# A change to a kernel

A Trainium2 kernel in raw Bass. Each change is traced through the code before it is run; then its result is given, and at the end why.

## The inputs

From the reference program:

~~~python
kernel_name = 'mk_dlrm_tower_d1_rec_r8_1ddd2b'
~~~

The reference program's inputs, by name, type and shape:

~~~text
dense_ctx: float32 [512, 16]
ids: int32 [512, 39]
tbl_0: float32 [1000, 16]
tbl_1: float32 [1250, 16]
tbl_2: float32 [1250, 16]
tbl_3: float32 [12500, 16]
tbl_4: float32 [125000, 16]
tbl_5: float32 [12500, 16]
tbl_6: float32 [1250, 16]
tbl_7: float32 [125000, 16]
tbl_8: float32 [1250, 16]
tbl_9: float32 [12500, 16]
tbl_10: float32 [1000, 16]
tbl_11: float32 [12500, 16]
tbl_12: float32 [1250, 16]
tbl_13: float32 [12500, 16]
tbl_14: float32 [1250, 16]
tbl_15: float32 [12500, 16]
tbl_16: float32 [125000, 16]
tbl_17: float32 [12500, 16]
tbl_18: float32 [125000, 16]
tbl_19: float32 [12500, 16]
tbl_20: float32 [125000, 16]
tbl_21: float32 [1000, 16]
tbl_22: float32 [12500, 16]
tbl_23: float32 [12500, 16]
tbl_24: float32 [1250, 16]
tbl_25: float32 [1000, 16]
tbl_26: float32 [125000, 16]
tbl_27: float32 [1250, 16]
tbl_28: float32 [125000, 16]
tbl_29: float32 [12500, 16]
tbl_30: float32 [1000, 16]
tbl_31: float32 [1250, 16]
tbl_32: float32 [1000, 16]
tbl_33: float32 [1250, 16]
tbl_34: float32 [125000, 16]
tbl_35: float32 [1000, 16]
tbl_36: float32 [1000, 16]
tbl_37: float32 [1250, 16]
tbl_38: float32 [1250, 16]
W_top1: float32 [400, 512]
b_top1: float32 [512]
W_top2: float32 [512, 256]
b_top2: float32 [256]
W_top3: float32 [256, 1]
L0_rec_f0: float32 [1521, 128]
L0_rec_f1: float32 [4992, 128]
L0_rec_f2: float32 [4992, 128]
~~~

## The kernel

This version passes the check below.

~~~python
import concourse.bass as bass
from concourse import mybir
from contextlib import ExitStack
F0, D, MAPS = 39, 16, 128
B, CB, SB = 512, 32, 8
CHUNKS = B // CB
COLS = CB * D
SUBS = CB // SB
BT, PER_BT = 128, 128 // CB
PAIR, PAIRS = 2 * CB, B // (2 * CB)
PARTS = 3
FQ, XQ = (F0 + 3) // 4, 32
FH, XH = 2 * FQ, 2 * XQ
SHIFTS = (F0 + 1) // 2
T0 = (SHIFTS + 2) // 3
T0_ROWS = [min(3, SHIFTS - 3 * t) * F0 for t in range(T0)]
FG = (F0 + 3) // 4
GG = MAPS // 32
H1, H2 = 512, 256
GROUPS = 5
HALVES = SUBS * GROUPS
V_FIELDS = [(8 * i, 8 * i + 4) for i in range(GROUPS)]
A_FIELDS = [(8 * i + 4, min(8 * i + 8, F0)) for i in range(GROUPS)]
LAST_A = A_FIELDS[-1][1] - A_FIELDS[-1][0]
MACS = 1 + 4 * (GROUPS - 2)
SCALED = GROUPS + 1
TAIL = 5
W1_PIECES = [(0, 4), (4, 8), (8, 10)]
GATHER_AT, GATHER_STEPS = 3, 21
SHIFT_BUFS = 4
Z0_AT = (2, 4, 7, 9, 12, 14, 15)
X1_AT = tuple(h + 1 for h in Z0_AT)
X1_HI_AT, X1_LO_AT, SUM0_AT = 17, 18, 19
XC_AT = 13
OUT2_AT = range(11, 27)
H1_AT, H1_ACT_AT = range(27, 27 + H1 // 128), 31
H2_AT, H2_ACT_AT = range(32, 32 + H2 // 128), 34
Y_AT = 35
S_AT = ((1, 4, 6, 9), (10, 12, 14, 17), (2, 6, 11, 17), (2, 6, 11, 17))
SPLIT_AT = (5, 8, 10, 13)
X0_TURN_AT = (15, 17)
SEL_A = 0
SEL_B = SEL_A + 3 * F0
SEL_F = SEL_B + T0 * 3 * F0
SEL_3 = SEL_F + FG * 128
IDB = SEL_3 + F0 + 1
SEL_COLS = IDB + 128
def s_at(k):
    return [[h + i for h in S_AT[k % PER_BT]] for i in range(2)]
def mac_count(tile, i, j):
    return MACS * tile + (1 if i == 0 else 1 + 4 * (i - 1) + j + 1)
def shifts_in(n):
    return sum(T0_ROWS[m % T0] // F0 for m in range(n % SHIFT_BUFS, n + 1, SHIFT_BUFS))
SHIFTS_IN_BLOCK = PER_BT * SHIFTS // SHIFT_BUFS
def group_before(tile, i, back):
    return (tile, i - back) if i >= back else (tile - 1, i - back + GROUPS)
def dlrm_tower(nc, dense_t, ids, table_rows, first_ids, first_table_rows, tables, w0a, w0b, w1, w2, wt1, wt1d,
               wt2, wt3, bt1, bt2, sel, eye_mask, x1_dram, y):
    fp32, bf16, f32r, i32 = mybir.dt.float32, mybir.dt.bfloat16, mybir.dt.float32r, mybir.dt.int32
    ALU, ACT, AX = mybir.AluOpType, mybir.ActivationFunctionType, mybir.AxisListType
    with ExitStack() as ctx:
        def sb(name, shape, dt=fp32):
            return ctx.enter_context(nc.sbuf_tensor(name, shape, dt))
        def bank(name):
            return ctx.enter_context(nc.psum_tensor(name, [128, 512], fp32))
        def sem(name):
            return ctx.enter_context(nc.semaphore(name))
        sel_sb = sb("sel_sb", [128, SEL_COLS], bf16)
        sel_a = sel_sb[:, SEL_A:SEL_A + 3 * F0]
        eye_sb = sb("eye_sb", [128, 128 + SB])
        mask = eye_sb[:, 128:128 + SB]
        w0_sb = sb("w0_sb", [3 * F0, T0, MAPS])
        w1_hi = sb("w1_hi", [128, 4 * FG, MAPS], f32r)
        w1_lo = sb("w1_lo", [128, 4 * FG, MAPS], f32r)
        w2_sb = sb("w2_sb", [128, F0, MAPS])
        wt1_sb = sb("wt1_sb", [128, 3, H1])
        wt1d_sb = sb("wt1d_sb", [D, H1])
        wt2_sb = sb("wt2_sb", [128, H1 // 128, H2])
        wt3_sb = sb("wt3_sb", [128, H2 // 128])
        bt1_sb = sb("bt1_sb", [128, H1 // 128])
        bt2_sb = sb("bt2_sb", [128, H2 // 128])
        dense_sb = sb("dense_sb", [D, B])
        ids_sb = sb("ids_sb", [128, PAIRS, FH], i32)
        table_rows_sb = sb("table_rows_sb", [128, 1, FH], i32)
        ids_now = sb("ids_now", [128, 1, FH], i32)
        first_ids_sb = sb("first_ids_sb", [128, 2, FQ], i32)
        first_table_rows_sb = sb("first_table_rows_sb", [128, 1, FQ], i32)
        e_first = sb("e_first", [128, 2, FQ, D])
        e_sb = sb("e_sb", [128, FH, D])
        e_rest = sb("e_rest", [128, D, FH])
        e_parts = sb("e_parts", [128, D, XH], bf16)
        x0t = sb("x0t", [128, 4, COLS], bf16)
        x0c = sb("x0c", [128, 4, SUBS, F0 + 1])
        a_sb = sb("a_sb", [3 * F0, COLS])
        b_sb = sb("b_sb", [3 * F0, SHIFT_BUFS, COLS])
        z0_sb = sb("z0_sb", [3 * F0, 2, COLS])
        z_first = sb("z_first", [3 * F0, T0, COLS])
        w0_raw = sb("w0_raw", [3 * F0, 2, T0, MAPS])
        x1_hi = sb("x1_hi", [128, 2, COLS], f32r)
        x1_lo = sb("x1_lo", [128, 2, COLS], f32r)
        scaled = sb("scaled", [128, 2, SCALED, 4, MAPS])
        sums = sb("sums", [128, 2, 4, MAPS])
        pace = sb("pace", [128, 1, FH], i32)
        x2t = sb("x2t", [128, 2, SUBS, MAPS])
        diag_sb = sb("diag_sb", [128, 2, SB, F0 + 1])
        s_sb = sb("s_sb", [128, 4 * FG, BT])
        out0 = sb("out0", [128, B])
        out2 = sb("out2", [128, BT])
        h1_sb = sb("h1_sb", [128, H1 // 128, BT])
        h2_sb = sb("h2_sb", [128, H2 // 128, BT])
        y_sb = sb("y_sb", [1, B])
        v_ps = [bank("v_ps0"), bank("v_ps1")]
        a_ps = [bank("a_ps0"), bank("a_ps1")]
        pair_ps = bank("pair_ps")
        x1_ps = bank("x1_ps")
        turn_ps = bank("turn_ps")
        s_ps = bank("s_ps")
        first_banks = [pair_ps, s_ps]
        w1_banks = v_ps + a_ps
        consts_in = sem("consts_in")
        first_ids_in = sem("first_ids_in")
        ids_in = sem("ids_in")
        w0_in = sem("w0_in")
        w1_in = [sem(f"w1_in{p}") for p in range(len(W1_PIECES))]
        late_in = sem("late_in")
        first_ids_moved = sem("first_ids_moved")
        first_in = [sem("first_in0"), sem("first_in1")]
        first_step = sem("first_step")
        first_split = sem("first_split")
        ids_moved = sem("ids_moved")
        e_in = sem("e_in")
        e_step = sem("e_step")
        e_split = sem("e_split")
        turned = sem("turned")
        x0t_ready = sem("x0t_ready")
        x0c_done = sem("x0c_done")
        x0c_ready = sem("x0c_ready")
        w0_ready = sem("w0_ready")
        w1_turned = sem("w1_turned")
        w1_hi_ready = sem("w1_hi_ready")
        w1_lo_ready = sem("w1_lo_ready")
        pads_ready = sem("pads_ready")
        a_done = sem("a_done")
        a_ready = sem("a_ready")
        pair_done = sem("pair_done")
        b_in = [sem(f"b_in{b}") for b in range(SHIFT_BUFS)]
        z0_ready = sem("z0_ready")
        x1_step = sem("x1_step")
        x1_hi_ready = sem("x1_hi_ready")
        x1_lo_ready = sem("x1_lo_ready")
        sum0_done = sem("sum0_done")
        v_done = sem("v_done")
        a_group_done = sem("a_group_done")
        macs = sem("macs")
        scaled_ready = sem("scaled_ready")
        tail_step = sem("tail_step")
        x2t_ready = sem("x2t_ready")
        diag_ready = sem("diag_ready")
        s_done = sem("s_done")
        s_ready = sem("s_ready")
        out2_done = sem("out2_done")
        out2_ready = sem("out2_ready")
        h1_done = sem("h1_done")
        h1_ready = sem("h1_ready")
        h2_done = sem("h2_done")
        h2_ready = sem("h2_ready")
        y_done = sem("y_done")
        y_ready = sem("y_ready")
        y_stored = sem("y_stored")
        def parts_of(e, part):
            return e[:, :, :].rearrange("p d (u r) -> p d u r", u=2)[:, :, :, FQ * part:min(FQ * (part + 1), XQ)]
        LATE = 8
        def exists(t, k):
            return not isinstance(t, int) or 0 <= 4 * t + k < CHUNKS
        def slots(eng, one, first=None, second=None):
            one(0, -2)
            if first:
                first()
            one(0, -1)
            if second:
                second()
            for k in range(PER_BT + 1):
                one(0, k)
            with eng.Fori(1, B // BT - 1) as t:
                for k in range(1, PER_BT + 1):
                    one(t, k)
            for k in range(1, PER_BT + 1):
                one(B // BT - 1, k)
            one(B // BT, 1)
        def mlp_step(t, k, h):
            if k == PER_BT:
                return t, h
            if k == 1 and (not isinstance(t, int) or t > 0):
                return t - 1, HALVES + h
            return None, None
        def tile_of(t, k, s):
            return SUBS * 4 * t + SUBS * k + s
        block = ctx.enter_context(nc.Block())
        @block.sync
        def _(sp):
            sp.dma_start(first_ids_sb[:, :, :], first_ids).then_inc(first_ids_in, 16)
            sp.dma_start(first_table_rows_sb[:, :, :], first_table_rows).then_inc(first_ids_in, 16)
            sp.dma_start(sel_sb[:, 0:SEL_F], sel.bitcast(bf16)[:, 0:SEL_F]).then_inc(consts_in, 16)
            sp.dma_start(sel_sb[:, SEL_3:SEL_COLS], sel.bitcast(bf16)[:, SEL_3:SEL_COLS]).then_inc(consts_in, 16)
            sp.dma_start(eye_sb[:, :], eye_mask).then_inc(consts_in, 16)
            sp.dma_start(w0_raw[:, 0, :, :], w0a).then_inc(w0_in, 16)
            sp.dma_start(w0_raw[:, 1, :, :], w0b).then_inc(w0_in, 16)
            sp.dma_start(ids_sb[:, :, :], ids).then_inc(ids_in, 16)
            sp.dma_start(table_rows_sb[:, :, :], table_rows).then_inc(ids_in, 16)
            sp.wait_ge(first_in[0], 16 * FQ)
            for p, (lo, hi) in enumerate(W1_PIECES):
                sp.dma_start(s_sb[:, GG * lo:GG * hi, :], w1[:, GG * lo:GG * hi, :]).then_inc(w1_in[p], 16)
            sp.wait_ge(first_in[1], 16 * FQ)
            sp.dma_start(w2_sb[:, :, :], w2).then_inc(late_in, 16)
            sp.dma_start(wt1_sb[:, :, :], wt1).then_inc(late_in, 16)
            sp.dma_start(wt1d_sb[:, :], wt1d).then_inc(late_in, 16)
            sp.dma_start(wt2_sb[:, :, :], wt2).then_inc(late_in, 16)
            sp.dma_start(wt3_sb[:, :], wt3).then_inc(late_in, 16)
            sp.dma_start(bt1_sb[:, :], bt1).then_inc(late_in, 16)
            sp.dma_start(bt2_sb[:, :], bt2).then_inc(late_in, 16)
            sp.dma_start(dense_sb[:, :], dense_t).then_inc(late_in, 16)
            def slot(t, k):
                if k < 0 or not exists(t, k + 1):
                    return
                for q, rows in enumerate(T0_ROWS):
                    n = T0 * k + q
                    if q == 0:
                        sp.wait_ge(a_ready, 4 * t + k + 2)
                    if q >= SHIFT_BUFS:
                        sp.wait_ge(z0_ready, T0 * 4 * t + n + T0 - SHIFT_BUFS + 1)
                    for s in range(rows // F0):
                        at = 3 * q + s
                        sp.dma_start(b_sb[F0 * s:F0 * (s + 1), n % SHIFT_BUFS, :],
                                     a_sb[at:at + F0, :]).then_inc(b_in[n % SHIFT_BUFS], 16)
            slots(sp, slot)
            sp.wait_ge(y_ready, B // BT)
            sp.dma_start(y, y_sb[:, :]).then_inc(y_stored, 16)
            sp.wait_ge(y_stored, 16)
        @block.gpsimd
        def _(pool):
            nc.gpsimd.memset(e_sb[:, FH - 1, :], 0.0).then_inc(pads_ready, 1)
            nc.gpsimd.memset(e_first[:, :, FQ - 1, :], 0.0).then_inc(pads_ready, 1)
            nc.gpsimd.memset(parts_of(e_parts, PARTS), 0.0).then_inc(pads_ready, 1)
            nc.gpsimd.memset(x0c[:, :, :, F0:F0 + 1], 1.0).then_inc(pads_ready, 1)
            pool.wait_ge(first_ids_in, 32)
            nc.gpsimd.tensor_tensor(first_ids_sb[:, :, :], first_ids_sb[:, :, :],
                                    first_table_rows_sb[:, :, :].broadcast_to([128, 2, FQ]),
                                    ALU.add).then_inc(first_ids_moved, 1)
            pool.wait_ge(pads_ready, 4)
            pool.wait_ge(first_ids_moved, 1)
            for n in range(2):
                for i in range(FQ):
                    rows = 128 if 3 * FQ + i < F0 else 3 * XQ
                    pool.indirect_dma_start(
                        out=e_first[0:rows, n, i, :], out_offset=None, in_=tables,
                        in_offset=bass.IndirectOffsetOnAxis(ap=first_ids_sb[0:rows, n, i:i + 1], axis=0))\
                        .then_inc(first_in[n], 16)
            pool.wait_ge(ids_in, 32)
            pool.wait_ge(consts_in, 48)
            def gather(pair, step):
                if step == 0:
                    if not isinstance(pair, int) or pair > 1:
                        pool.wait_ge(e_split, pair - 1)
                    nc.gpsimd.tensor_tensor(ids_now[:, :, :], ids_sb[:, bass.ds(pair, 1), :],
                                            table_rows_sb[:, :, :], ALU.add).then_inc(ids_moved, 1)
                    return
                for i in range(FH * (step - 1) // (GATHER_STEPS - 1), FH * step // (GATHER_STEPS - 1)):
                    rows = 128 if FH + i < F0 else XH
                    pool.indirect_dma_start(
                        out=e_sb[0:rows, i, :], out_offset=None, in_=tables,
                        in_offset=bass.IndirectOffsetOnAxis(ap=ids_now[0:rows, 0, i:i + 1], axis=0)).then_inc(e_in, 16)
            def slot(t, k):
                diag_at, copy_at = s_at(k)
                for h in range(HALVES):
                    if k % 2 == 1 and h == GATHER_AT + 1 and exists(t, k + 3):
                        pool.wait_ge(ids_moved, 2 * t + (k + 3) // 2)
                    if h in diag_at and exists(t, k - 1):
                        s = diag_at.index(h)
                        before = tile_of(t, k - 1, s)
                        pool.wait_ge(x0c_ready, 4 * t + k)
                        if not isinstance(t, int) or before >= 2:
                            pool.wait_ge(s_done, before - 1)
                        nc.gpsimd.tensor_tensor(
                            diag_sb[:, s % 2, :, :],
                            x0c[:, (k - 1) % 4, s:s + 1, :].broadcast_to([128, SB, F0 + 1]),
                            mask.rearrange("p (b a) -> p b a", a=1).broadcast_to([128, SB, F0 + 1]),
                            ALU.mult).then_inc(diag_ready, 1)
                    if k % 2 == 1 and h == GATHER_AT + 1 and exists(t, k + 3):
                        nc.gpsimd.tensor_tensor(pace[:, :, :], table_rows_sb[:, :, :], table_rows_sb[:, :, :],
                                                ALU.add)
                    if k % 2 == 1 and h >= GATHER_AT and exists(t, k + 3):
                        gather(2 * t + (k + 3) // 2, h - GATHER_AT)
                    step = h + HALVES - GATHER_AT
                    if k % 2 == 0 and k > -2 and step < GATHER_STEPS and exists(t, k + 2):
                        gather(2 * t + (k + 2) // 2, step)
            slots(pool, slot)
        @block.scalar
        def _(act):
            def turn_out(n):
                act.wait_ge(turned, n + 1)
                nc.scalar.activation(x0t[:, n, :].rearrange("p (s d b) -> p d s b", s=SUBS, d=D),
                                     turn_ps[:, :].rearrange("p (d s b) -> p d s b", d=D, s=SUBS),
                                     ACT.Copy).then_inc(x0t_ready, 1)
            def round_w1(p):
                lo, hi = W1_PIECES[p]
                for r in range(4):
                    act.wait_ge(w1_turned, 4 * p + r + 1)
                    nc.scalar.activation(w1_hi[:, 4 * lo + r:4 * hi:4, :],
                                         w1_banks[r][:, 0:(hi - lo) * MAPS].rearrange("p (i m) -> p i m", m=MAPS),
                                         ACT.Copy).then_inc(w1_hi_ready, 1)
            turn_out(0)
            def scale(t, k, s, bank, fields, to):
                lo, hi = fields
                for j in range(hi - lo):
                    last = nc.scalar.activation(scaled[:, s % 2, to, j, :], bank[:, j * MAPS:(j + 1) * MAPS],
                                                ACT.Copy, scale=x0c[:, k % 4, s, lo + j:lo + j + 1])
                last.then_inc(scaled_ready, 1)
            def slot(t, k):
                diag_at, copy_at = s_at(k)
                for h in range(HALVES):
                    tile, step = mlp_step(t, k, h)
                    if h in copy_at and exists(t, k - 1):
                        s = copy_at.index(h)
                        act.wait_ge(s_done, tile_of(t, k - 1, s) + 1)
                        at = (k - 1) % PER_BT * CB + s * SB
                        nc.scalar.activation(s_sb[:, 0:F0 + 1, at:at + SB].rearrange("p f b -> p b f"),
                                             s_ps[:, 0:SB * (F0 + 1)].rearrange("p (b f) -> p b f", b=SB),
                                             ACT.Copy).then_inc(s_ready, 1)
                    if h == XC_AT + 1 and exists(t, k + 1):
                        act.wait_ge(x0c_done, 4 * t + k + 2)
                        if not isinstance(t, int) or 4 * t + k + 1 >= 4:
                            act.wait_ge(diag_ready, tile_of(t, k - 2, 0))
                            act.wait_ge(x2t_ready, tile_of(t, k - 2, 0))
                        nc.scalar.activation(x0c[:, (k + 1) % 4, :, 0:F0],
                                             turn_ps[:, 0:SUBS * F0].rearrange("p (s f) -> p s f", s=SUBS),
                                             ACT.Copy).then_inc(x0c_ready, 1)
                    if h == X1_HI_AT and exists(t, k + 1):
                        act.wait_ge(x1_step, T0 * (4 * t + k + 2))
                        nc.scalar.activation(x1_hi[:, (k + 1) % 2, :], x1_ps[:, :], ACT.Copy).then_inc(x1_hi_ready, 1)
                    if k % 2 == 0 and k > -2 and h - 1 in X0_TURN_AT and exists(t, k + 2):
                        part = X0_TURN_AT.index(h - 1)
                        act.wait_ge(turned, 4 * t + k + 2 + part + 1)
                        for q in range(2):
                            last = nc.scalar.activation(
                                x0t[:, (k + 2 + q) % 4, :].rearrange("p (s d b) -> p d s b", s=SUBS, d=D)
                                [:, D // 2 * part:D // 2 * (part + 1), :, :],
                                turn_ps[:, :].rearrange("p (d q s b) -> p d q s b", d=D // 2, q=2, s=SUBS)
                                [:, :, q, :, :], ACT.Copy)
                        last.then_inc(x0t_ready, 1)
                    if h == HALVES - 1 and k == -1:
                        turn_out(1)
                    if h == HALVES - 1 and exists(t, k + 2):
                        act.wait_ge(a_done, 4 * t + k + 3)
                        nc.scalar.activation(a_sb[:, :], pair_ps[0:3 * F0, :], ACT.Copy).then_inc(a_ready, 1)
                    if step == OUT2_AT[-1] + 1:
                        act.wait_ge(out2_done, tile + 1)
                        nc.scalar.activation(out2[:, :], s_ps[:, 0:BT], ACT.Copy).then_inc(out2_ready, 1)
                    if step == H1_ACT_AT:
                        act.wait_ge(late_in, 16 * LATE)
                        act.wait_ge(h1_done, tile + 1)
                        for m in range(H1 // 128):
                            last = nc.scalar.activation(h1_sb[:, m, :], turn_ps[:, m * BT:(m + 1) * BT], ACT.Relu,
                                                        bias=bt1_sb[:, m:m + 1])
                        last.then_inc(h1_ready, 1)
                    if step == H2_ACT_AT:
                        act.wait_ge(h2_done, tile + 1)
                        for m in range(H2 // 128):
                            last = nc.scalar.activation(h2_sb[:, m, :], pair_ps[:, m * BT:(m + 1) * BT], ACT.Relu,
                                                        bias=bt2_sb[:, m:m + 1])
                        last.then_inc(h2_ready, 1)
                    if step == Y_AT + 1:
                        act.wait_ge(y_done, tile + 1)
                        row = tile * BT if isinstance(t, int) else act.snap(tile * BT)
                        nc.scalar.activation(y_sb[:, bass.ds(row, BT)], turn_ps[0:1, 0:BT],
                                             ACT.Copy).then_inc(y_ready, 1)
                    if exists(t, k):
                        s, i = h // GROUPS, h % GROUPS
                        n = HALVES * k + h
                        if h == 0:
                            act.wait_ge(x0c_ready, 4 * t + k + 1)
                        if i == 0 and (not isinstance(t, int) or tile_of(t, k, s) >= 2):
                            act.wait_ge(x2t_ready, tile_of(t, k, s) - 1)
                        if i == GROUPS - 1:
                            act.wait_ge(v_done, HALVES * 4 * t + n + 1)
                            scale(t, k, s, v_ps[n % 2], V_FIELDS[i], i)
                        act.wait_ge(a_group_done, HALVES * 4 * t + n + 1)
                        scale(t, k, s, a_ps[n % 2], A_FIELDS[i], i + 1 if i == GROUPS - 1 else i)
            def rest_of_w1():
                round_w1(1)
                round_w1(2)
            slots(act, slot, lambda: round_w1(0), rest_of_w1)
        @block.vector
        def _(dve):
            def split(step, whole, rest, part, step_done, before, split_done):
                if step == 0:
                    nc.vector.tensor_copy(part(0), whole).then_inc(step_done, 1)
                    dve.wait_ge(step_done, before + 1)
                if step == 1:
                    nc.vector.tensor_tensor(rest, whole, part(0), ALU.subtract).then_inc(step_done, 1)
                    dve.wait_ge(step_done, before + 2)
                if step == 2:
                    nc.vector.tensor_copy(part(1), rest).then_inc(step_done, 1)
                    dve.wait_ge(step_done, before + 3)
                if step == 3:
                    nc.vector.tensor_tensor(part(2), rest, part(1), ALU.subtract).then_inc(split_done, 1)
            def split_first(n):
                dve.wait_ge(first_in[n], 16 * FQ)
                for step in range(4):
                    split(step, e_first[:, n, :, :].rearrange("p i d -> p d i"), e_rest[:, :, FQ * n:FQ * (n + 1)],
                          lambda part: parts_of(e_parts, part)[:, :, n, :], first_step, 3 * n, first_split)
            def split_pair(pair, step):
                if step == 0:
                    dve.wait_ge(e_in, 16 * FH * pair)
                    dve.wait_ge(turned, 2 * pair)
                split(step, e_sb[:, :, :].rearrange("p (u i) d -> p d u i", u=2),
                      e_rest[:, :, :].rearrange("p d (u i) -> p d u i", u=2),
                      lambda part: parts_of(e_parts, part), e_step, 3 * (pair - 1), e_split)
            def low_w1(p):
                lo, hi = W1_PIECES[p]
                for r in range(4):
                    dve.wait_ge(w1_hi_ready, 4 * p + r + 1)
                    nc.vector.tensor_tensor(w1_lo[:, 4 * lo + r:4 * hi:4, :],
                                            w1_banks[r][:, 0:(hi - lo) * MAPS].rearrange("p (i m) -> p i m", m=MAPS),
                                            w1_hi[:, 4 * lo + r:4 * hi:4, :].bitcast(fp32),
                                            ALU.subtract).then_inc(w1_lo_ready, 1)
            dve.wait_ge(pads_ready, 4)
            split_first(0)
            dve.wait_ge(w0_in, 32)
            nc.vector.tensor_tensor(w0_sb[:, :, :], w0_raw[:, 0, :, :], w0_raw[:, 1, :, :],
                                    ALU.add).then_inc(w0_ready, 1)
            def sum_tile(t, k, s, step):
                tile = tile_of(t, k, s)
                part, acc = scaled[:, s % 2, :, :, :], sums[:, s % 2, :, :]
                if step == 0:
                    dve.wait_ge(scaled_ready, SCALED * tile + 4)
                    nc.vector.tensor_tensor(part[:, 0:2, :, :], part[:, 0:2, :, :], part[:, 2:4, :, :],
                                            ALU.add).then_inc(tail_step, 1)
                if step == 1:
                    dve.wait_ge(tail_step, TAIL * tile + 1)
                    dve.wait_ge(scaled_ready, SCALED * tile + SCALED)
                    flat = part.rearrange("p g f m -> p (g f) m")
                    nc.vector.tensor_tensor(flat[:, 0:4 + LAST_A, :], flat[:, 0:4 + LAST_A, :],
                                            flat[:, 16:20 + LAST_A, :], ALU.add).then_inc(tail_step, 1)
                if step == 2:
                    dve.wait_ge(tail_step, TAIL * tile + 2)
                    nc.vector.tensor_tensor(part[:, 0, :, :], part[:, 0, :, :], part[:, 1, :, :],
                                            ALU.add).then_inc(tail_step, 1)
                if step == 3:
                    dve.wait_ge(tail_step, TAIL * tile + 3)
                    dve.wait_ge(macs, mac_count(tile, GROUPS - 2, 3))
                    nc.vector.tensor_tensor(acc, acc, part[:, 0, :, :], ALU.add).then_inc(tail_step, 1)
                if step == 4:
                    dve.wait_ge(tail_step, TAIL * tile + 4)
                    nc.vector.tensor_tensor(acc[:, 0:2, :], acc[:, 0:2, :], acc[:, 2:4, :],
                                            ALU.add).then_inc(tail_step, 1)
                    dve.wait_ge(tail_step, TAIL * tile + 5)
                    if not isinstance(t, int) or 4 * t + k >= 2:
                        dve.wait_ge(s_done, tile - 2 * SUBS + 1)
                    nc.vector.tensor_tensor(x2t[:, k % 2, s, :], acc[:, 0, :], acc[:, 1, :],
                                            ALU.add).then_inc(x2t_ready, 1)
            def slot(t, k):
                for h in range(HALVES):
                    s, i = h // GROUPS, h % GROUPS
                    before = (k, s - 1) if s > 0 else (k - 1, SUBS - 1)
                    if h in Z0_AT and k != -1 and exists(t, k + 1):
                        q = Z0_AT.index(h)
                        rows = T0_ROWS[q]
                        n0 = T0 * 4 * t + T0 * (k + 1) + q
                        n = T0 * k + q
                        buf = n % SHIFT_BUFS
                        dve.wait_ge(b_in[buf], 16 * SHIFTS_IN_BLOCK * t + 16 * shifts_in(n))
                        dve.wait_ge(x1_step, n0 - 1)
                        nc.vector.tensor_tensor(z0_sb[0:rows, q % 2, :], b_sb[0:rows, buf, :], a_sb[0:rows, :],
                                                ALU.mult).then_inc(z0_ready, 1)
                    if exists(t, before[0]) and (exists(t, k) or s == 0):
                        sum_tile(t, before[0], before[1], i)
                    if exists(t, k):
                        n = HALVES * k + h
                        tile = tile_of(t, k, s)
                        lo, hi = V_FIELDS[i]
                        if h == 0:
                            dve.wait_ge(x0c_ready, 4 * t + k + 1)
                        if i < GROUPS - 1:
                            dve.wait_ge(v_done, HALVES * 4 * t + n + 1)
                        if i == 0:
                            if not isinstance(t, int) or tile >= 2:
                                dve.wait_ge(x2t_ready, tile - 1)
                            nc.vector.tensor_tensor(
                                sums[:, s % 2, :, :], v_ps[n % 2][:, :].rearrange("p (f m) -> p f m", f=4),
                                x0c[:, k % 4, s, lo:hi].rearrange("p (f a) -> p f a", a=1)
                                .broadcast_to([128, 4, MAPS]), ALU.mult).then_inc(macs, 1)
                        elif i < GROUPS - 1:
                            for j in range(4):
                                if i == 1 and j == 0:
                                    dve.wait_ge(macs, mac_count(tile, 0, 0))
                                if i > 1 and j in (0, 3):
                                    dve.wait_ge(macs, mac_count(tile, i - 1, 2 if j == 0 else 3))
                                nc.vector.scalar_tensor_tensor(
                                    out=sums[:, s % 2, j, :], in0=v_ps[n % 2][:, j * MAPS:(j + 1) * MAPS],
                                    scalar=x0c[:, k % 4, s, lo + j:lo + j + 1], in1=sums[:, s % 2, j, :],
                                    op0=ALU.mult, op1=ALU.add).then_inc(macs, 1)
                    if h == X1_LO_AT and exists(t, k + 1):
                        dve.wait_ge(x1_hi_ready, 4 * t + k + 2)
                        nc.vector.tensor_tensor(x1_lo[:, (k + 1) % 2, :], x1_ps[:, :],
                                                x1_hi[:, (k + 1) % 2, :].bitcast(fp32),
                                                ALU.subtract).then_inc(x1_lo_ready, 1)
                    if h == SUM0_AT and exists(t, k + 1):
                        at = (4 * t + k + 1) * CB
                        nc.vector.tensor_reduce(
                            out0[:, bass.ds(at, CB)].rearrange("p (s b) -> p s b", s=SUBS),
                            x1_ps[:, :].rearrange("p (s d b) -> p s b d", s=SUBS, d=D),
                            axis=AX.X, op=ALU.add).then_inc(sum0_done, 1)
                    if k % 2 == 0 and k > -2 and h in SPLIT_AT and exists(t, k + 2):
                        split_pair(2 * t + (k + 2) // 2, SPLIT_AT.index(h))
            def first_pairs():
                dve.wait_ge(w0_ready, 1)
                dve.wait_ge(a_ready, 1)
                for i, rows in enumerate(T0_ROWS):
                    dve.wait_ge(pair_done, i + 1)
                    nc.vector.tensor_tensor(z_first[0:rows, i, :], first_banks[i % 2][0:rows, :],
                                            a_sb[0:rows, :], ALU.mult).then_inc(z0_ready, 1)
                low_w1(0)
                split_first(1)
            def rest_of_w1():
                low_w1(1)
                low_w1(2)
            slots(dve, slot, first_pairs, rest_of_w1)
        @block.tensor
        def _(pe):
            pe.wait_ge(consts_in, 48)
            def turn_first(n):
                pe.wait_ge(first_split, n + 1)
                if n > 0:
                    pe.wait_ge(x0t_ready, n)
                    pe.wait_ge(x0c_ready, 1)
                for d in range(D):
                    for q in range(4):
                        rows = slice(XQ * q, XQ * (q + 1))
                        mm = nc.tensor.matmul(turn_ps[rows, CB * d:CB * (d + 1)],
                                              e_parts[rows, d, XQ * n:XQ * (n + 1)],
                                              sel_sb[rows, IDB + XQ * q:IDB + XQ * (q + 1)], start=True, stop=True)
                mm.then_inc(turned, 1)
            def turn_w1(p):
                lo, hi = W1_PIECES[p]
                pe.wait_ge(w1_in[p], 16)
                raw = s_sb[:, GG * lo:GG * hi, :].rearrange("p (i j) m -> p i j m", j=GG)
                for n in range(GG):
                    for r in range(4):
                        if p > 0 and n == 0:
                            pe.wait_ge(w1_lo_ready, 4 * (p - 1) + r + 1)
                        j, rows = (r + n) % GG, slice(32 * r, 32 * r + 32)
                        mm = nc.tensor.matmul(w1_banks[r][32 * j:32 * j + 32, 0:(hi - lo) * MAPS]
                                              .rearrange("p (i m) -> p i m", m=MAPS),
                                              eye_sb[rows, 32 * r:32 * r + 32], raw[rows, :, j, :],
                                              start=True, stop=True)
                        if n == GG - 1:
                            mm.then_inc(w1_turned, 1)
            turn_first(0)
            def x0t_events(t, k):
                return 1 if isinstance(t, int) and 4 * t + k == 0 else 4 * t + 2 * (k // 2 + 1)
            def wait_x0_turned(t, k):
                pairs = 2 * t + (k + 1) // 2 + 1
                pe.wait_ge(x0t_ready, 2 * (pairs if not isinstance(t, int) else min(pairs, PAIRS)))
            def group(acc, t, k, s, fields):
                lo, hi = fields
                cols = slice(128 * s, 128 * s + 128)
                to = acc[:, 0:(hi - lo) * MAPS]
                high, low = x1_hi[:, k % 2, cols], x1_lo[:, k % 2, cols]
                w_high = w1_hi[:, lo:hi, :].rearrange("g f m -> g (f m)")
                w_low = w1_lo[:, lo:hi, :].rearrange("g f m -> g (f m)")
                nc.tensor.matmul(to, high, w_high, start=True, stop=False)
                nc.tensor.matmul(to, high, w_low, start=False, stop=False)
                return nc.tensor.matmul(to, low, w_high, start=False, stop=True)
            def slot(t, k):
                diag_at, copy_at = s_at(k)
                for h in range(HALVES):
                    tile, step = mlp_step(t, k, h)
                    turns_x0 = k % 2 == 0 and k > -2 and h in X0_TURN_AT and exists(t, k + 2)
                    if turns_x0:
                        if h == X0_TURN_AT[0]:
                            pe.wait_ge(e_split, 2 * t + (k + 2) // 2)
                            pe.wait_ge(x0c_ready, 4 * t + k + 2)
                        else:
                            pe.wait_ge(x0t_ready, 4 * t + k + 3)
                    if k == -1 and h == HALVES - 2:
                        turn_first(1)
                    if h in X1_AT and k != -1 and exists(t, k + 1):
                        q = X1_AT.index(h)
                        rows = T0_ROWS[q]
                        pe.wait_ge(z0_ready, T0 * 4 * t + T0 * (k + 1) + q + 1)
                        if q == 0:
                            pe.wait_ge(sum0_done, 4 * t + k + 1)
                        nc.tensor.matmul(x1_ps[:, :], w0_sb[0:rows, q, :], z0_sb[0:rows, q % 2, :],
                                         start=(q == 0), stop=(q == T0 - 1)).then_inc(x1_step, 1)
                    if h == XC_AT and exists(t, k + 1):
                        pe.wait_ge(x0t_ready, x0t_events(t, k + 1))
                        if k != -1:
                            wait_x0_turned(t, k)
                        if tile is not None and k == 1:
                            pe.wait_ge(h1_ready, tile + 1)
                        if k == 2 and (not isinstance(t, int) or t > 0):
                            pe.wait_ge(y_ready, t)
                        for s in range(SUBS):
                            mm = nc.tensor.matmul(turn_ps[:, F0 * s:F0 * (s + 1)],
                                                  x0t[:, (k + 1) % 4, 128 * s:128 * s + 128],
                                                  sel_sb[:, SEL_3:SEL_3 + F0], start=True, stop=True)
                        mm.then_inc(x0c_done, 1)
                    if h == HALVES - 1 and exists(t, k + 2):
                        pe.wait_ge(x0t_ready, x0t_events(t, k + 2))
                        if tile is not None and k == 1:
                            pe.wait_ge(h2_ready, tile + 1)
                        nc.tensor.matmul(pair_ps[0:3 * F0, :], sel_a, x0t[:, (k + 2) % 4, :],
                                         start=True, stop=True).then_inc(a_done, 1)
                    if step is not None and step in OUT2_AT:
                        q = OUT2_AT.index(step)
                        if q == 0:
                            pe.wait_ge(late_in, 16 * LATE)
                            pe.wait_ge(s_ready, tile_of(t, PER_BT, 0))
                        for f in range(F0 * q // len(OUT2_AT), F0 * (q + 1) // len(OUT2_AT)):
                            mm = nc.tensor.matmul(s_ps[:, 0:BT], w2_sb[:, f, :], s_sb[:, f, :],
                                                  start=(f == 0), stop=(f == F0 - 1))
                        if f == F0 - 1:
                            mm.then_inc(out2_done, 1)
                    if step is not None and step in H1_AT:
                        m = H1_AT.index(step)
                        if m == 0:
                            pe.wait_ge(out2_ready, tile + 1)
                            pe.wait_ge(sum0_done, 4 * tile + 4)
                            wait_x0_turned(t, k)
                        cols = slice(m * 128, (m + 1) * 128)
                        to = turn_ps[:, m * BT:(m + 1) * BT]
                        nc.tensor.matmul(to, wt1_sb[:, 0, cols], out0[:, bass.ds(tile * BT, BT)],
                                         start=True, stop=False)
                        nc.tensor.matmul(to, wt1_sb[:, 1, cols], s_sb[:, F0, :], start=False, stop=False)
                        nc.tensor.matmul(to, wt1_sb[:, 2, cols], out2[:, :], start=False, stop=False)
                        mm = nc.tensor.matmul(to, wt1d_sb[:, cols], dense_sb[:, bass.ds(tile * BT, BT)],
                                              start=False, stop=True)
                        if m == len(H1_AT) - 1:
                            mm.then_inc(h1_done, 1)
                    if step is not None and step in H2_AT:
                        m = H2_AT.index(step)
                        if m == 0:
                            pe.wait_ge(h1_ready, tile + 1)
                            if exists(t, k + 1):
                                pe.wait_ge(a_ready, 4 * t + k + 2)
                        for q in range(H1 // 128):
                            mm = nc.tensor.matmul(pair_ps[:, m * BT:(m + 1) * BT], wt2_sb[:, q, m * 128:(m + 1) * 128],
                                                  h1_sb[:, q, :], start=(q == 0), stop=(q == H1 // 128 - 1))
                        if m == len(H2_AT) - 1:
                            mm.then_inc(h2_done, 1)
                    if step == Y_AT:
                        pe.wait_ge(h2_ready, tile + 1)
                        if exists(t, k + 1):
                            pe.wait_ge(x0c_ready, 4 * t + k + 2)
                        for q in range(H2 // 128):
                            mm = nc.tensor.matmul(turn_ps[0:1, 0:BT], wt3_sb[:, q:q + 1], h2_sb[:, q, :],
                                                  start=(q == 0), stop=(q == H2 // 128 - 1))
                        mm.then_inc(y_done, 1)
                    if exists(t, k):
                        s, i = h // GROUPS, h % GROUPS
                        n = HALVES * k + h
                        if isinstance(t, int) and t == 0 and n == 0:
                            pe.wait_ge(w1_lo_ready, 4 * len(W1_PIECES))
                        if h == 0:
                            pe.wait_ge(x1_lo_ready, 4 * t + k + 1)
                        if not isinstance(t, int) or HALVES * 4 * t + n >= 2:
                            at, last = group_before(tile_of(t, k, s), i, 2)
                            if last == GROUPS - 1:
                                pe.wait_ge(scaled_ready, SCALED * at + SCALED - 1)
                            else:
                                pe.wait_ge(macs, mac_count(at, last, 3))
                        group(v_ps[n % 2], t, k, s, V_FIELDS[i]).then_inc(v_done, 1)
                        if not isinstance(t, int) or HALVES * 4 * t + n >= 2:
                            pe.wait_ge(scaled_ready, SCALED * at + (SCALED if last == GROUPS - 1 else last + 1))
                        group(a_ps[n % 2], t, k, s, A_FIELDS[i]).then_inc(a_group_done, 1)
                    if turns_x0:
                        part = X0_TURN_AT.index(h)
                        for d in range(D // 2):
                            for half in range(2):
                                rows = slice(XH * half, XH * (half + 1))
                                mm = nc.tensor.matmul(turn_ps[rows, PAIR * d:PAIR * (d + 1)],
                                                      e_parts[rows, D // 2 * part + d, :],
                                                      sel_sb[rows, IDB + XH * half:IDB + XH * half + PAIR],
                                                      start=True, stop=True)
                        mm.then_inc(turned, 1)
                    if h in diag_at and exists(t, k - 1):
                        s = diag_at.index(h)
                        before = tile_of(t, k - 1, s)
                        if s == 0 and tile is not None and k == 1:
                            pe.wait_ge(out2_ready, tile + 1)
                        pe.wait_ge(diag_ready, before + 1)
                        pe.wait_ge(x2t_ready, before + 1)
                        if not isinstance(t, int) or before > 0:
                            pe.wait_ge(s_ready, before)
                        nc.tensor.matmul(s_ps[:, 0:SB * (F0 + 1)], x2t[:, (k - 1) % 2, s, :],
                                         diag_sb[:, s % 2, :, :].rearrange("p b f -> p (b f)"),
                                         start=True, stop=True).then_inc(s_done, 1)
            def first_pairs():
                def select(i):
                    if i >= 2:
                        pe.wait_ge(z0_ready, i - 1)
                    nc.tensor.matmul(first_banks[i % 2][0:T0_ROWS[i], :],
                                     sel_sb[:, SEL_B + 3 * F0 * i:SEL_B + 3 * F0 * i + T0_ROWS[i]],
                                     x0t[:, 0, :], start=True, stop=True).then_inc(pair_done, 1)
                pe.wait_ge(a_ready, 1)
                for i in range(2):
                    select(i)
                pe.wait_ge(w0_ready, 1)
                for i, rows in enumerate(T0_ROWS):
                    if i + 2 < T0:
                        select(i + 2)
                    pe.wait_ge(z0_ready, i + 1)
                    nc.tensor.matmul(x1_ps[:, :], w0_sb[0:rows, i, :], z_first[0:rows, i, :],
                                     start=(i == 0), stop=(i == T0 - 1)).then_inc(x1_step, 1)
                    if i == T0 - 3:
                        turn_w1(0)
            def rest_of_w1():
                turn_w1(1)
                turn_w1(2)
            slots(pe, slot, first_pairs, rest_of_w1)
def constants():
    import numpy as np
    one = 0x3F80
    sel = np.zeros((128, SEL_COLS), np.uint16)
    f = np.arange(F0)
    for part in range(PARTS):
        row = f // FQ * XQ + part * FQ + f % FQ
        for s in range(3):
            sel[row, SEL_A + s * F0 + f] = one
        for s in range(SHIFTS):
            sel[row[(f + s) % F0], SEL_B + s * F0 + f] = one
        for field in range(F0):
            sel[row[field], SEL_F + 32 * field:SEL_F + 32 * (field + 1)] = one
        sel[row, SEL_3 + f] = one
    sel[np.arange(128), IDB + np.arange(128)] = one
    eye_mask = np.zeros((128, 128 + SB), np.float32)
    eye_mask[np.arange(128), np.arange(128)] = 1
    eye_mask[np.arange(128), 128 + np.arange(128) % SB] = 1
    return sel, eye_mask
def kernel(dense_ctx, ids, W_top1, b_top1, W_top2, b_top2, W_top3, L0_rec_f0, L0_rec_f1, L0_rec_f2, **tables):
    import numpy as np
    import concourse.bacc as bacc
    from concourse.bass_utils import run_bass_kernel_spmd
    sel, eye_mask = constants()
    f = np.arange(F0)
    def pair_rows(w, mirrored):
        out = np.zeros((3 * F0, T0, MAPS), np.float32)
        for s in range(1 if mirrored else 0, SHIFTS):
            g = (f + s) % F0
            out[s % 3 * F0 + f, s // 3] = w[g * F0 + f if mirrored else f * F0 + g]
        return out
    f0, f1, f2 = (np.asarray(a) for a in (L0_rec_f0, L0_rec_f1, L0_rec_f2))
    padded = np.zeros((4 * FG, MAPS, MAPS), np.float32)
    padded[0:F0] = f1.reshape(F0, MAPS, MAPS)
    def by_groups(a, groups):
        a = np.concatenate([a, np.zeros((len(a), 4 * FQ - F0), np.int32)], axis=1)
        a = a.reshape(-1, 128 // groups, groups, 4 * FQ // groups)
        return a.transpose(2, 1, 0, 3).reshape(128, -1, 4 * FQ // groups)
    sizes = [len(tables[f"tbl_{i}"]) for i in range(F0)]
    table_rows = np.tile(np.array([sum(sizes[:i]) for i in range(F0)], np.int32), (PAIR, 1))
    all_ids = np.asarray(ids)
    arrays = {
        "dense_t": np.asarray(dense_ctx).T,
        "ids_in": by_groups(all_ids, 2),
        "table_rows": by_groups(table_rows, 2),
        "first_ids": by_groups(all_ids[0:PAIR], 4),
        "first_table_rows": by_groups(table_rows[0:CB], 4),
        "tables": np.concatenate([np.asarray(tables[f"tbl_{i}"]) for i in range(F0)]),
        "w0a": pair_rows(f0, False),
        "w0b": pair_rows(f0, True),
        "w1": padded.reshape(FG, 4, GG, 32, MAPS).transpose(1, 3, 0, 2, 4).reshape(128, FG * GG, MAPS),
        "w2": f2.reshape(F0, MAPS, MAPS).transpose(1, 0, 2),
        "wt1": np.asarray(W_top1)[0:3 * MAPS].reshape(3, MAPS, H1).transpose(1, 0, 2),
        "wt1d": np.asarray(W_top1)[3 * MAPS:],
        "wt2": np.asarray(W_top2).reshape(H1 // 128, 128, H2).transpose(1, 0, 2),
        "wt3": np.asarray(W_top3).reshape(H2 // 128, 128).T,
        "bt1": np.asarray(b_top1).reshape(H1 // 128, 128).T,
        "bt2": np.asarray(b_top2).reshape(H2 // 128, 128).T,
        "sel": sel,
        "eye_mask": eye_mask,
    }
    arrays = {"in_" + n: np.ascontiguousarray(a) for n, a in arrays.items()}
    nc = bacc.Bacc("TRN2", target_bir_lowering=False, num_devices=1)
    a = {n: nc.dram_tensor(n, x.shape, mybir.dt.from_np(x.dtype), kind="ExternalInput").ap() for n, x in arrays.items()}
    y = nc.dram_tensor("out_y", (1, B), mybir.dt.float32, kind="ExternalOutput").ap()
    x1_dram = nc.dram_tensor("x1_dram", (2, MAPS, COLS), mybir.dt.float32, kind="Internal").ap()
    dlrm_tower(nc, a["in_dense_t"], a["in_ids_in"], a["in_table_rows"], a["in_first_ids"],
               a["in_first_table_rows"], a["in_tables"], a["in_w0a"], a["in_w0b"],
               a["in_w1"], a["in_w2"], a["in_wt1"], a["in_wt1d"], a["in_wt2"], a["in_wt3"], a["in_bt1"], a["in_bt2"],
               a["in_sel"], a["in_eye_mask"], x1_dram, y)
    r = run_bass_kernel_spmd(nc, [arrays], core_ids=[0])
    return r.results[0]["out_y"].reshape(B, 1)
~~~

## The check

Each version is built for the chip and then run in the instruction-level simulator with its race detector on. The run must end, and the outputs must be finite and agree with the reference within bounds. A version can fail by a data race, a semaphore race, a deadlock, NaN or inf, wrong values, a read of memory that it has not written, or a refusal by the build. The simulator fills memory that was never written with NaN and refuses most reads of bytes that still belong to an earlier tile. The race detector takes semaphore waits and drains, with what follows from them, as order. Queue order serves between TensorE's matmuls and transposes, except in the row-tile case below; on another engine it does not order a compute instruction's write after an earlier compute instruction's read, whatever the distance. It also counts as data races, when nothing orders them, two engines on one PSUM bank and 32-partition quadrant, reads included; two matmuls from different row tiles of one tiling mode into one bank and quadrant; and two Pool instructions in which different Q7 cores both read or both write the same 16 partitions, the cores being counted from each operand's start partition. A wait on an engine's compute instruction covers its earlier compute instructions. Most reads of SBUF or PSUM bytes last written under another tensor's name are refused, padding included.

## Change 1, to the kernel above

~~~diff
--- before.py
+++ after.py
@@ -26,6 +26,7 @@
 SCALED = GROUPS + 1
 TAIL = 5
 W1_PIECES = [(0, 4), (4, 8), (8, 10)]
+WARM_FIRST, WARM_EACH = 16, 8
 GATHER_AT, GATHER_STEPS = 3, 21
 SHIFT_BUFS = 4
 Z0_AT = (2, 4, 7, 9, 12, 14, 15)
@@ -124,13 +125,14 @@
         w1_in = [sem(f"w1_in{p}") for p in range(len(W1_PIECES))]
         late_in = sem("late_in")
         first_ids_moved = sem("first_ids_moved")
-        first_in = [sem("first_in0"), sem("first_in1")]
+        first_in = [[sem(f"first_in0_{i}") for i in range(FQ // 2)], [sem("first_in1")]]
         first_step = sem("first_step")
         first_split = sem("first_split")
         ids_moved = sem("ids_moved")
         e_in = sem("e_in")
         e_step = sem("e_step")
         e_split = sem("e_split")
+        zeros_ready = sem("zeros_ready")
         turned = sem("turned")
         x0t_ready = sem("x0t_ready")
         x0c_done = sem("x0c_done")
@@ -207,10 +209,11 @@
             sp.dma_start(w0_raw[:, 1, :, :], w0b).then_inc(w0_in, 16)
             sp.dma_start(ids_sb[:, :, :], ids).then_inc(ids_in, 16)
             sp.dma_start(table_rows_sb[:, :, :], table_rows).then_inc(ids_in, 16)
-            sp.wait_ge(first_in[0], 16 * FQ)
+            for arrived in first_in[0]:
+                sp.wait_ge(arrived, 32)
             for p, (lo, hi) in enumerate(W1_PIECES):
                 sp.dma_start(s_sb[:, GG * lo:GG * hi, :], w1[:, GG * lo:GG * hi, :]).then_inc(w1_in[p], 16)
-            sp.wait_ge(first_in[1], 16 * FQ)
+            sp.wait_ge(first_in[1][0], 16 * FQ)
             sp.dma_start(w2_sb[:, :, :], w2).then_inc(late_in, 16)
             sp.dma_start(wt1_sb[:, :, :], wt1).then_inc(late_in, 16)
             sp.dma_start(wt1d_sb[:, :], wt1d).then_inc(late_in, 16)
@@ -238,6 +241,7 @@
             sp.wait_ge(y_stored, 16)
         @block.gpsimd
         def _(pool):
+            nc.gpsimd.memset(x0t[:, 0, :], 0.0).then_inc(zeros_ready, 1)
             nc.gpsimd.memset(e_sb[:, FH - 1, :], 0.0).then_inc(pads_ready, 1)
             nc.gpsimd.memset(e_first[:, :, FQ - 1, :], 0.0).then_inc(pads_ready, 1)
             nc.gpsimd.memset(parts_of(e_parts, PARTS), 0.0).then_inc(pads_ready, 1)
@@ -254,7 +258,7 @@
                     pool.indirect_dma_start(
                         out=e_first[0:rows, n, i, :], out_offset=None, in_=tables,
                         in_offset=bass.IndirectOffsetOnAxis(ap=first_ids_sb[0:rows, n, i:i + 1], axis=0))\
-                        .then_inc(first_in[n], 16)
+                        .then_inc(first_in[n][i // 2 if n == 0 else 0], 16)
             pool.wait_ge(ids_in, 32)
             pool.wait_ge(consts_in, 48)
             def gather(pair, step):
@@ -404,7 +408,8 @@
                 if step == 3:
                     nc.vector.tensor_tensor(part(2), rest, part(1), ALU.subtract).then_inc(split_done, 1)
             def split_first(n):
-                dve.wait_ge(first_in[n], 16 * FQ)
+                for arrived in first_in[n]:
+                    dve.wait_ge(arrived, 16 * FQ // len(first_in[n]))
                 for step in range(4):
                     split(step, e_first[:, n, :, :].rearrange("p i d -> p d i"), e_rest[:, :, FQ * n:FQ * (n + 1)],
                           lambda part: parts_of(e_parts, part)[:, :, n, :], first_step, 3 * n, first_split)
@@ -527,7 +532,15 @@
             slots(dve, slot, first_pairs, rest_of_w1)
         @block.tensor
         def _(pe):
+            def warm(n):
+                for _ in range(n):
+                    nc.tensor.matmul(v_ps[0][:, :], x0t[:, 0, 0:128], x0t[:, 0, :], start=True, stop=True)
+            pe.wait_ge(zeros_ready, 1)
+            warm(WARM_FIRST)
             pe.wait_ge(consts_in, 48)
+            for arrived in first_in[0][:-1]:
+                pe.wait_ge(arrived, 32)
+                warm(WARM_EACH)
             def turn_first(n):
                 pe.wait_ge(first_split, n + 1)
                 if n > 0:
~~~

### Trace

1. The diff, hunk by hunk.
- `WARM_FIRST, WARM_EACH = 16, 8`: two new loop counts.
- `first_in` becomes nested: `FQ // 2` = 5 semaphores `first_in0_0..4`, and a list holding `first_in1`.
- A new semaphore `zeros_ready`.
- Sync queue: five waits of 32 before the `w1` loads; `first_in[1][0]` at `16 * FQ` before the late loads.
- GpSimd: a new first instruction, a memset of `x0t[:, 0, :]` (bf16, 128 × 512) that increments `zeros_ready`.
- First gathers: the increment goes to `first_in[n][i // 2 if n == 0 else 0]`.
- `split_first`: waits on every semaphore of `first_in[n]`.
- TensorE: `warm(n)` matmuls read `x0t[:, 0, :]` and write `v_ps[0]`: 16 after `zeros_ready`, then 8 after each of four gather semaphores.

2. Gather counts. FQ = (39 + 3) // 4 = 10. For n = 0, i = 0, 1 go to `first_in0_0`, i = 4, 5 to `first_in0_2`, and i = 8, 9 to `first_in0_4`; each semaphore ends at 2 × 16 = 32. For n = 1 all ten gathers go to `first_in1`, which ends at 160.
The waits: sync takes 32 on each of the five and 160 on `first_in1`. In `split_first(0)`, `16 * FQ // len(first_in[n])` is 160 // 5 = 32; in `split_first(1)` it is 160 // 1 = 160. TensorE takes 32 on `first_in0_0..3`.
Can a wait be met by a partial mix of two DMAs? The Trainium skill's "DMA: Bandwidth & Descriptors" warns that this happens when a wait is below the total of the DMAs in flight on a shared semaphore. Every wait here equals the final total of its semaphore, so both DMAs have landed. `zeros_ready` has one increment and one wait at 1.

3. `split_first(0)` still waits for all ten gathers into `e_first[:, 0]` before its first read, and the `w1` loads still follow all ten.

4. Deadlock? The memset is first on GpSimd and waits on nothing. The gathers depend on `first_ids_in`, `pads_ready` and `first_ids_moved`, none of which comes from TensorE. All five new TensorE waits are therefore met without TensorE's help, and `turn_first(0)` is reached.

5. Operands. The memset targets SBUF, which GpSimd may write. The matmul has a bf16 stationary operand of 128 × 128 and a bf16 moving operand of 128 × 512; the output is 512 fp32 columns, 2 KiB, exactly one bank. All bytes read were written under the name `x0t` by the memset, and `pe.wait_ge(zeros_ready, 1)` precedes the first read. The values are zeros. Six semaphores replace two and one more is added, a net gain of five. No memory is allocated.

6. Neighbours on GpSimd. The next instruction is the memset of `e_sb[:, FH - 1, :]`. Both operands start at partition 0 and span 128 partitions, so core k writes partitions 16k..16k+15 in both, and the tensors differ. The rule about different Q7 cores on the same 16 partitions is not met.

7. Write after read on `x0t[:, 0, :]`. The next writer is the activation in `turn_out(0)`, behind `act.wait_ge(turned, n + 1)`, value 1. That increment is `mm.then_inc(turned, 1)` on the last matmul of `turn_first(0)`, which is issued after all 16 + 4 × 8 = 48 warm matmuls. The check lets a wait on an engine's compute instruction cover its earlier compute instructions, and the Trainium skill's "TensorE: Matmul & The Clock Gate" states that matmuls start and end in program order. The warm reads have finished before ScalarE overwrites the slot. The memset is ordered before the same write through `zeros_ready`, TensorE, then `turned`. The activation covers all s, d, b (4 × 16 × 8 = 512 columns), so no zero of the memset survives.

8. `v_ps[0]` against later TensorE writes. `w1_banks = v_ps + a_ps`, so `w1_banks[0]` is `v_ps[0]`. Its next writer is `turn_w1(0)`: for r = 0, n = 0..3 gives j = 0, 1, 2, 3, each matmul with `rows = slice(0, 32)` into partitions 32j..32j+32, columns 0..512. These are 32-row tiles, and the warm matmuls use the whole 128-row array. Is that a write across row tiles with only queue order between them? The bank rule names different row tiles of one tiling mode, and these two shapes are different modes. Queue order serves between these two; a semaphore path is traced as well. Inside `first_pairs`, ahead of `turn_w1(0)`, TensorE executes `pe.wait_ge(a_ready, 1)`. `a_ready` is incremented by the ScalarE copy that follows `act.wait_ge(a_done, 4 * t + k + 3)`, value 1 at t = 0, k = -2. `a_done` is incremented by the `pair_ps` matmul at h = 19 of slot (0, -2), issued after the warm matmuls. That matmul itself follows `pe.wait_ge(x0t_ready, x0t_events(t, k + 2))`, value 1, which is set by `turn_out(0)` behind `turned`. The chain of waits puts every warm write before `turn_w1(0)`.

9. Direct neighbours on TensorE. The last warm matmul is followed by `turn_first(0)`, whose 32-row matmuls write `turn_ps` and read `e_parts` and `sel_sb`. It is a different bank and different SBUF tensors, so nothing is shared. Consecutive warm matmuls write the same bank from the same full tile, where queue order holds. `pe.wait_ge(consts_in, 48)` still precedes the first read of `sel_sb`.

10. Other engines on `v_ps[0]`. The first ScalarE read is in `round_w1(0)` behind `w1_turned` ≥ 1, incremented by a matmul of `turn_w1(0)`; the first VectorE read is in `low_w1(0)` behind `w1_hi_ready` ≥ 1. Both come after step 8's chain, so no other engine touches the bank during the warm-up.

11. Values in PSUM. The warm matmuls leave zeros and set written-bits in `v_ps[0]`. The Trainium skill's "PSUM — Partial Sum Buffer" states that the first matmul of a group clears the bits over its bank and quadrants and overwrites. All matmuls of `turn_w1` carry `start=True`, their four quadrants cover 128 partitions, and `round_w1` reads only columns `0:(hi - lo) * MAPS`, which they write. In `group` the first matmul also has `start=True`. Nothing accumulates onto the warm-up's output.

12. Weighing. The counts on the split semaphores match their totals, the new waits have independent producers, and the new operands are legal and initialised. The riskiest new access is the warm read of `x0t[:, 0, :]` against the ScalarE overwrite, closed by `act.wait_ge(turned, n + 1)`; next is the reuse of `v_ps[0]` by the row-tiled `turn_w1(0)`, closed by `pe.wait_ge(a_ready, 1)`. The arithmetic of the result is unchanged. The version is expected to pass.

Verdict before the run: it passes the check (chance of passing: 90 in 100).

### Result

The version passed the check.

## Why change 1 passed

A near version failed with a semaphore race:

~~~text
SemaphoreRace: PE (I-6034) waits for semaphore $109 first_in0 >= 16, which can be met by Pool (I-397) (incremented it to 16) and also by Pool (I-424) (incremented it to 160): on hardware the wait may pass after either.
~~~

From that version to this one:

~~~diff
--- before.py
+++ after.py
@@ -27,5 +27,5 @@
 TAIL = 5
 W1_PIECES = [(0, 4), (4, 8), (8, 10)]
-WARM_FIRST, WARM_EACH = 16, 4
+WARM_FIRST, WARM_EACH = 16, 8
 GATHER_AT, GATHER_STEPS = 3, 21
 SHIFT_BUFS = 4
@@ -126,5 +126,5 @@
         late_in = sem("late_in")
         first_ids_moved = sem("first_ids_moved")
-        first_in = [sem("first_in0"), sem("first_in1")]
+        first_in = [[sem(f"first_in0_{i}") for i in range(FQ // 2)], [sem("first_in1")]]
         first_step = sem("first_step")
         first_split = sem("first_split")
@@ -210,8 +210,9 @@
             sp.dma_start(ids_sb[:, :, :], ids).then_inc(ids_in, 16)
             sp.dma_start(table_rows_sb[:, :, :], table_rows).then_inc(ids_in, 16)
-            sp.wait_ge(first_in[0], 16 * FQ)
+            for arrived in first_in[0]:
+                sp.wait_ge(arrived, 32)
             for p, (lo, hi) in enumerate(W1_PIECES):
                 sp.dma_start(s_sb[:, GG * lo:GG * hi, :], w1[:, GG * lo:GG * hi, :]).then_inc(w1_in[p], 16)
-            sp.wait_ge(first_in[1], 16 * FQ)
+            sp.wait_ge(first_in[1][0], 16 * FQ)
             sp.dma_start(w2_sb[:, :, :], w2).then_inc(late_in, 16)
             sp.dma_start(wt1_sb[:, :, :], wt1).then_inc(late_in, 16)
@@ -258,5 +259,5 @@
                         out=e_first[0:rows, n, i, :], out_offset=None, in_=tables,
                         in_offset=bass.IndirectOffsetOnAxis(ap=first_ids_sb[0:rows, n, i:i + 1], axis=0))\
-                        .then_inc(first_in[n], 16)
+                        .then_inc(first_in[n][i // 2 if n == 0 else 0], 16)
             pool.wait_ge(ids_in, 32)
             pool.wait_ge(consts_in, 48)
@@ -408,5 +409,6 @@
                     nc.vector.tensor_tensor(part(2), rest, part(1), ALU.subtract).then_inc(split_done, 1)
             def split_first(n):
-                dve.wait_ge(first_in[n], 16 * FQ)
+                for arrived in first_in[n]:
+                    dve.wait_ge(arrived, 16 * FQ // len(first_in[n]))
                 for step in range(4):
                     split(step, e_first[:, n, :, :].rearrange("p i d -> p d i"), e_rest[:, :, FQ * n:FQ * (n + 1)],
@@ -537,6 +539,6 @@
             warm(WARM_FIRST)
             pe.wait_ge(consts_in, 48)
-            for n in range(1, FQ):
-                pe.wait_ge(first_in[0], 16 * n)
+            for arrived in first_in[0][:-1]:
+                pe.wait_ge(arrived, 32)
                 warm(WARM_EACH)
             def turn_first(n):
~~~

The weak point is the new set of TensorE waits that pace the warm-up on the first gathers. The rule comes from the message and from the DMA page named in step 2: when several DMAs in flight share a semaphore, a wait below their total does not say which of them has landed.

The near version sent all ten gathers of n = 0 to one semaphore with `.then_inc(first_in[n], 16)` and waited with `pe.wait_ge(first_in[0], 16 * n)` for n = 1..9. The message names the first of these waits: PE (I-6034) at `first_in0 >= 16` can be met by Pool (I-397) or by Pool (I-424), likely the first and the tenth gather.

This version splits the gathers with `first_in[n][i // 2 if n == 0 else 0]`. Each of the five semaphores receives 2 × 16 = 32, and `pe.wait_ge(arrived, 32)` asks for that total. The sync waits and `16 * FQ // len(first_in[n])` = 160 // 5 = 32 do the same. The kernel before the change had one semaphore too, but it was waited on only at `16 * FQ` = 160, the total.

The warm matmuls read no gathered data, so the near version's early pass would likely shift only timing on a chip (not run).

The trace in hindsight. Step 2 decided it: it counted 32 on each of the five semaphores and 160 on `first_in1`, and found every wait equal to its semaphore's final total, which is enough and which the near version's TensorE waits did not meet. The pass settles, for the checker, the two reuse questions: the ScalarE overwrite of `x0t[:, 0, :]` behind `turned` in step 7, and the row-tiled writes of `turn_w1(0)` into `v_ps[0]` behind `a_ready` in step 8. No step rested on left-out lines or a guess.

To carry over. When a change adds a wait on the progress of a group of DMAs, add up the increments that each semaphore receives from DMAs that can be in flight together, and check that every wait leaves out only increments that are ordered after the wait or after the increments it counts, even when the wait only paces warm-up work.
